# Retimed placement of the router and modulation steps among the attention units of batch 1

A Trainium2 kernel in raw Bass, reviewed for correctness before it was run.

## The reference

~~~python
import numpy as np
import jax
import jax.numpy as jnp
def _softmax(x, axis=-1):
    return jax.nn.softmax(x, axis=axis)
def _gelu(x):
    return jax.nn.gelu(x, approximate=True)
def _silu(x):
    return jax.nn.silu(x)
def _sigmoid(x):
    return jax.nn.sigmoid(x)
def _layernorm(x, axis=-1, eps=1e-05):
    m = jnp.mean(x, axis=axis, keepdims=True)
    v = jnp.var(x, axis=axis, keepdims=True)
    return (x - m) / jnp.sqrt(v + eps)
def _scatter_add(tgt, idx, src, axis=0):
    return tgt.at[idx].add(src)
def _segment_sum(src, seg, n):
    return jax.ops.segment_sum(src, seg, n)
kernel_name = 'mk_adaln_d1_jaxref_r8_6d157e'
def setup_inputs(seed: int=0):
    np.random.seed(seed)
    _w = jnp.asarray
    def _L0_attn_setup():
        import jax, jax.numpy as jnp
        import numpy as np
        import math
        HEADS = 16
        LN_EPS = 1e-05
        def _layernorm(x, w, b):
            mu = jnp.mean(x, axis=-1, keepdims=True)
            var = jnp.mean((x - mu) ** 2, axis=-1, keepdims=True)
            return (x - mu) * jax.lax.rsqrt(var + LN_EPS) * w + b
        key = jax.random.key(seed)
        ks = jax.random.split(key, 8)
        b, t, e = (2, 256, 128)
        s = e // HEADS
        sc = 1.0 / math.sqrt(e)
        inp = {'x': jax.random.normal(ks[0], (b, t, e), dtype=jnp.float32), 'Wk': jax.random.normal(ks[1], (e, e), dtype=jnp.float32) * sc, 'Wq': jax.random.normal(ks[2], (e, e), dtype=jnp.float32) * sc, 'Wv': jax.random.normal(ks[3], (e, e), dtype=jnp.float32) * sc, 'Wo': jax.random.normal(ks[4], (e, e), dtype=jnp.float32) * sc, 'bo': jnp.zeros((e,), dtype=jnp.float32), 'kln_w': jnp.ones((s,), dtype=jnp.float32), 'kln_b': jnp.zeros((s,), dtype=jnp.float32), 'qln_w': jnp.ones((s,), dtype=jnp.float32), 'qln_b': jnp.zeros((s,), dtype=jnp.float32)}
        return inp
    _L0_attn_in = _L0_attn_setup()
    def _L0_ffn_setup():
        import jax, jax.numpy as jnp
        import numpy as np
        MIN_EXPERT_CAPACITY = 4
        CAPACITY_FACTOR = 1.0
        def _moe_forward(x, router_w, w1, b1, w2, b2):
            B, S, D = x.shape
            E = router_w.shape[1]
            G = 1
            T = B * S
            C = max(int(round(CAPACITY_FACTOR * T / E)), MIN_EXPERT_CAPACITY)
            xt = x.reshape(G, T, D)
            logits = jnp.einsum('gtd,de->gte', xt, router_w)
            probs = jax.nn.softmax(logits, axis=-1)
            gate = jnp.max(probs, axis=-1)
            idx = jnp.argmax(probs, axis=-1)
            emask = jax.nn.one_hot(idx, E, dtype=x.dtype)
            pos = jnp.cumsum(emask, axis=1) * emask - 1.0
            pos = pos.astype(jnp.int32)
            slot = jax.nn.one_hot(pos, C, dtype=x.dtype)
            dispatch = emask[..., None] * slot
            combine = dispatch * gate[..., None, None]
            expert_inputs = jnp.einsum('gtd,gtec->gecd', xt, dispatch)
            h = jax.nn.relu(jnp.einsum('gecd,edf->gecf', expert_inputs, w1) + b1[None, :, None, :])
            expert_outputs = jnp.einsum('gecf,efd->gecd', h, w2) + b2[None, :, None, :]
            out = jnp.einsum('gecd,gtec->gtd', expert_outputs, combine)
            return out.reshape(B, S, D)
        key = jax.random.key(seed)
        k0, k1, k2, k3 = jax.random.split(key, 4)
        B, S, D, E, F = (4, 256, 128, 8, 512)
        x = jax.random.normal(k0, (B, S, D), dtype=jnp.float32)
        router_w = jax.random.normal(k1, (D, E), dtype=jnp.float32) * D ** (-0.5)
        w1 = jax.random.normal(k2, (E, D, F), dtype=jnp.float32) * D ** (-0.5)
        b1 = jnp.zeros((E, F), dtype=jnp.float32)
        w2 = jax.random.normal(k3, (E, F, D), dtype=jnp.float32) * F ** (-0.5)
        b2 = jnp.zeros((E, D), dtype=jnp.float32)
        return {'x': x, 'router_w': router_w, 'w1': w1, 'b1': b1, 'w2': w2, 'b2': b2}
    _L0_ffn_in = _L0_ffn_setup()
    _L0_c = _w((lambda *s: np.random.randn(*s).astype(np.float32) * 0.05)(2, 128))
    _L0_wmod = _w((lambda *s: np.random.randn(*s).astype(np.float32) * 0.05)(128, 6 * 128) * 128 ** (-0.5))
    _d = {'L0_attn_x': _L0_attn_in['x'], 'L0_attn_Wk': _L0_attn_in['Wk'], 'L0_attn_Wq': _L0_attn_in['Wq'], 'L0_attn_Wv': _L0_attn_in['Wv'], 'L0_attn_Wo': _L0_attn_in['Wo'], 'L0_attn_bo': _L0_attn_in['bo'], 'L0_attn_kln_w': _L0_attn_in['kln_w'], 'L0_attn_kln_b': _L0_attn_in['kln_b'], 'L0_attn_qln_w': _L0_attn_in['qln_w'], 'L0_attn_qln_b': _L0_attn_in['qln_b'], 'L0_ffn_router_w': _L0_ffn_in['router_w'], 'L0_ffn_w1': _L0_ffn_in['w1'], 'L0_ffn_b1': _L0_ffn_in['b1'], 'L0_ffn_w2': _L0_ffn_in['w2'], 'L0_ffn_b2': _L0_ffn_in['b2'], 'L0_c': _L0_c, 'L0_wmod': _L0_wmod}
    _x0 = _d['L0_attn_x']
    _d['L0_attn_x'] = jax.random.normal(jax.random.fold_in(jax.random.key(seed), 1), (2, 1024, 128), dtype=_x0.dtype)
    del _x0
    return _d
def reference(L0_attn_x, L0_attn_Wk, L0_attn_Wq, L0_attn_Wv, L0_attn_Wo, L0_attn_bo, L0_attn_kln_w, L0_attn_kln_b, L0_attn_qln_w, L0_attn_qln_b, L0_ffn_router_w, L0_ffn_w1, L0_ffn_b1, L0_ffn_w2, L0_ffn_b2, L0_c, L0_wmod):
    def _L0_attn_ref(x, Wk, Wq, Wv, Wo, bo, kln_w, kln_b, qln_w, qln_b):
        import jax, jax.numpy as jnp
        import numpy as np
        import math
        HEADS = 16
        LN_EPS = 1e-05
        def _layernorm(x, w, b):
            mu = jnp.mean(x, axis=-1, keepdims=True)
            var = jnp.mean((x - mu) ** 2, axis=-1, keepdims=True)
            return (x - mu) * jax.lax.rsqrt(var + LN_EPS) * w + b
        b, t, e = x.shape
        h = HEADS
        s = e // h
        scale = 1.0 / math.sqrt(s)
        k = (x @ Wk).reshape(b, t, h, s)
        q = (x @ Wq).reshape(b, t, h, s)
        v = (x @ Wv).reshape(b, t, h, s)
        k = _layernorm(k, kln_w, kln_b)
        q = _layernorm(q, qln_w, qln_b)
        dot = jnp.einsum('bqhs,bkhs->bhqk', q, k) * scale
        causal = jnp.tril(jnp.ones((t, t), dtype=bool))
        dot = jnp.where(causal, dot, -jnp.inf)
        attn = jax.nn.softmax(dot, axis=-1)
        out = jnp.einsum('bhqk,bkhs->bqhs', attn, v).reshape(b, t, e)
        return out @ Wo + bo
    def _L0_ffn_ref(x, router_w, w1, b1, w2, b2):
        import jax, jax.numpy as jnp
        import numpy as np
        MIN_EXPERT_CAPACITY = 4
        CAPACITY_FACTOR = 1.0
        def _moe_forward(x, router_w, w1, b1, w2, b2):
            B, S, D = x.shape
            E = router_w.shape[1]
            G = 1
            T = B * S
            C = max(int(round(CAPACITY_FACTOR * T / E)), MIN_EXPERT_CAPACITY)
            xt = x.reshape(G, T, D)
            logits = jnp.einsum('gtd,de->gte', xt, router_w)
            probs = jax.nn.softmax(logits, axis=-1)
            gate = jnp.max(probs, axis=-1)
            idx = jnp.argmax(probs, axis=-1)
            emask = jax.nn.one_hot(idx, E, dtype=x.dtype)
            pos = jnp.cumsum(emask, axis=1) * emask - 1.0
            pos = pos.astype(jnp.int32)
            slot = jax.nn.one_hot(pos, C, dtype=x.dtype)
            dispatch = emask[..., None] * slot
            combine = dispatch * gate[..., None, None]
            expert_inputs = jnp.einsum('gtd,gtec->gecd', xt, dispatch)
            h = jax.nn.relu(jnp.einsum('gecd,edf->gecf', expert_inputs, w1) + b1[None, :, None, :])
            expert_outputs = jnp.einsum('gecf,efd->gecd', h, w2) + b2[None, :, None, :]
            out = jnp.einsum('gecd,gtec->gtd', expert_outputs, combine)
            return out.reshape(B, S, D)
        return _moe_forward(x, router_w, w1, b1, w2, b2)
    x = L0_attn_x
    mod = (_silu(L0_c) @ L0_wmod).reshape(L0_c.shape[0], 6, 1, -1)
    sa, ca, ga, sb, cb, gb = (mod[:, 0], mod[:, 1], mod[:, 2], mod[:, 3], mod[:, 4], mod[:, 5])
    ga = (2 * (ga >= 0) - 1) * jnp.maximum(jnp.abs(ga), 0.25)
    gb = (2 * (gb >= 0) - 1) * jnp.maximum(jnp.abs(gb), 0.25)
    h = _layernorm(x, axis=-1) * (1 + ca) + sa
    x = x + ga * _L0_attn_ref(h, L0_attn_Wk, L0_attn_Wq, L0_attn_Wv, L0_attn_Wo, L0_attn_bo, L0_attn_kln_w, L0_attn_kln_b, L0_attn_qln_w, L0_attn_qln_b)
    h = _layernorm(x, axis=-1) * (1 + cb) + sb
    x = x + gb * _L0_ffn_ref(h, L0_ffn_router_w, L0_ffn_w1, L0_ffn_b1, L0_ffn_w2, L0_ffn_b2)
    return x
_drawn_inputs = setup_inputs
def setup_inputs(seed=0):
    import zlib
    import numpy as np
    out = dict(_drawn_inputs(seed))
    spreads = {'L0_attn_bo': (0.0, 0.294),
     'L0_attn_kln_w': (1.0, 0.6),
     'L0_attn_kln_b': (0.0, 2.0),
     'L0_attn_qln_w': (1.0, 0.6),
     'L0_attn_qln_b': (0.0, 2.0),
     'L0_ffn_b1': (0.0, 0.8),
     'L0_ffn_b2': (0.0, 0.8)}
    factors = {}
    for name, (base, spread) in spreads.items():
        noise = np.random.default_rng([zlib.crc32(name.encode()), seed]).standard_normal(out[name].shape)
        drawn = base * np.exp(spread * noise) if base else spread * noise
        out[name] = jnp.asarray(drawn.astype(out[name].dtype))
    for name, factor in factors.items():
        out[name] = (out[name] * factor).astype(out[name].dtype)
    return out
~~~

## The kernel before

This version passed the check below.

Parts that the change does not touch are left out, as marked.

~~~python
from contextlib import ExitStack
import concourse.bass as bass
from concourse import mybir
F32 = mybir.dt.float32
BF16 = mybir.dt.bfloat16
I32 = mybir.dt.int32
U32 = mybir.dt.uint32
ALU = mybir.AluOpType
ACT = mybir.ActivationFunctionType
AX = mybir.AxisListType
P = 128
EPS = 1e-5
NEG = -1e30
FAR = 1e6
Q_PART = [0, 0, 1, 0, 2, 1]
K_PART = [0, 1, 0, 2, 0, 1]
TERMS = len(Q_PART)
SAFE = 64.0
BF16_ONES = 1.0 + 0x3F80 / 2.0 ** 23
def adaln_block(nc, x, Wk, Wq, Wv, Wo, bo, kln_w, kln_b, qln_w, qln_b,
                router_w, w1, b1, w2, b2, c, wmod, out):
    B, T, D = x.shape
    HD = kln_w.shape[0]
    H = D // HD
    E = router_w.shape[1]
    F = w1.shape[2]
    FC = F // P
    NT = T // P
    TT = B * NT
    CAP = B * T // E
    NS = E * CAP
    SPE = CAP // P
    NP = H // 2
    SCALE = 1.0 / float(HD) ** 0.5
    XW = D + 4
    assert D == P and HD == 8 and E == 8 and NT == 8 and T * 4 == 8 * 512
    KM = 2 * TERMS * HD
    ON_POOL = (Q_PART.count(2) + K_PART.count(2))
    STACK_DMAS = [2 * TERMS - ON_POOL, 2 * TERMS]
    ALL_QUERIES = [[(0, 0, 4)], [(0, 4, 4)], [(1, 1, 3), (3, 3, 1)], [(1, 4, 4)],
                   [(2, 2, 2), (6, 6, 2)], [(2, 4, 4)], [(3, 4, 4)], [(4, 4, 4)], [(5, 5, 3), (7, 7, 1)]]
    FIRST_HALF = [[(0, 0, 4)], [(1, 1, 3), (3, 3, 1)], [(2, 2, 2)]]
    SECOND_HALF = [[(0, 4, 4)], [(1, 4, 4)], [(2, 4, 4)], [(3, 4, 4)], [(4, 4, 4)], [(5, 5, 3), (7, 7, 1)],
                   [(6, 6, 2)]]
    ROUNDS = ([(0, p, ALL_QUERIES, 0, NT) for p in range(NP)]
              + [(1, p, FIRST_HALF, 0, NT // 2) for p in range(NP)]
              + [(1, p, SECOND_HALF, NT // 2, NT // 2) for p in range(NP)])
    NR = len(ROUNDS)
    NU = [len(r[2]) for r in ROUNDS]
    FIRST = [sum(NU[:r]) for r in range(NR + 1)]
    WHERE = [(r, u) for r in range(NR) for u in range(NU[r])]
    TOTAL = len(WHERE)
    TOKEN_UNIT = {9: 4, 3: 1, 7: 5}
    def masked(n):
        r, u = WHERE[n]
        return any(j == i0 for j, i0, _ in ROUNDS[r][2][u])
    def width(n):
        r, u = WHERE[n]
        return sum(count for _, _, count in ROUNDS[r][2][u]) * P
    STAGES = TT // 4
    STEPS = ["turn", "project", "modulate", "turn_h", "logits", "counts"]
    ORDER = [(0, "turn"), (1, "turn"), (0, "project"), (0, "modulate"), (0, "turn_h"), (0, "logits"),
             (0, "counts"), (1, "project"), (1, "modulate"), (1, "turn_h"), (1, "logits"), (1, "counts"),
             (2, "turn"), (2, "project"), (2, "modulate"), (2, "turn_h"), (2, "logits"), (2, "counts")]
    ORDER += [(3, step) for step in STEPS]
    ON_PE = [step for step in ORDER if step[1] != "modulate"]
    SIDE = {(0, 2): ("parts", 0), (0, 6): ("parts", 1), (1, 2): ("parts", 2), (1, 6): ("parts", 3),
            (2, 2): ("rows", 0), (3, 2): ("bias", 0), (3, 6): ("bias", 1)}
    for item, at in zip(ORDER, ((9, 0), (15, 0), (15, 2), (16, 0), (17, 0), (17, 2), (17, 4), (18, 0), (18, 1),(19, 1), (19, 3), (19, 6), (20, 2), (20, 4), (21, 0), (21, 6), (22, 1), (22, 4))):
        SIDE[at] = item
    assert B == 2 and NT == 8 and STAGES == 4 and len(set(SIDE)) == len(SIDE)
    ROUTER_EXP = {(17, 5): 0, (20, 0): 1, (22, 5): 2}
    SCATTERS = {18: 3, 19: 1, 20: 3, 21: 1, 22: 2, 23: 2}
    UNITS = [(half, e) for half in range(SPE) for e in range(E)]
    GROUP = E // 2
    NY = 4
    assert SPE == 2
    xs_dram = nc.dram_tensor("dispatched", [NS, XW], F32, kind="Internal").ap()
    xl_dram = nc.dram_tensor("dispatched_last", [NS, XW], F32, kind="Internal").ap()
    out_rows = out.rearrange("b t d -> (b t) d")
    with ExitStack() as ctx:
        def sb(name, shape, dt=F32):
            return ctx.enter_context(nc.sbuf_tensor(name, shape, dt))
        def ps(name, shape):
            return ctx.enter_context(nc.psum_tensor(name, shape, F32))
        def sem(name):
            return ctx.enter_context(nc.semaphore(name))
        psS = [ps("psS0", [P, 2, 512]), ps("psS1", [P, 2, 512])]
        psO = [ps("psO0", [P, 512]), ps("psO1", [P, 512])]
        psN = ps("psN", [P, 512])
        psM = ps("psM", [P, 512])
        ident = sb("ident", [P, P])
        onesb = sb("onesb", [P, P], BF16)
        upper = sb("upper", [P, P], BF16)
        e8 = sb("e8", [HD, P])
        mask = sb("mask", [P, T])
        desc8 = sb("desc8", [P, NT, E])
        tokid = sb("tokid", [P, TT])
        zeros = sb("zeros", [P, XW * SPE])
        epsc = sb("epsc", [P, 1])
        warm = sb("warm", [P, 1])
        xt = sb("xt", [P, TT, D])
        wst = sb("wst", [P, 2, D])
        wmean = sb("wmean", [P, 2 * H])
        wcen = sb("wcen", [P, 2, D])
        wqk = sb("wqk", [P, 2, D])
        wv = sb("wv", [P, D])
        wo = sb("wo", [P, D])
        bob = sb("bob", [P, D])
        lnr = sb("lnr", [4, HD])
        lnb = sb("lnb", [1, 4, HD])
        crow = sb("crow", [B, D])
        wm = sb("wm", [P, 6 * D])
        rw = sb("rw", [P, E])
        b1r = sb("b1r", [E, F])
        ownr = sb("ownr", [1, 2, P])
        own = sb("own", [P, 2])
        cT = sb("cT", [P, B])
        silu = sb("silu", [P, 3, B])
        silub = sb("silub", [P, B, P])
        sT = sb("sT", [P, B])
        lnT = sb("lnT", [HD, 4])
        lncol = sb("lncol", [P, 4])
        b1c = sb("b1c", [P, FC, E])
        modc = sb("modc", [P, 2, B])
        modr = sb("modr", [P, B, 4, D])
        gsign = sb("gsign", [P, B, 2, D])
        wog = sb("wog", [P, B, D])
        bog = sb("bog", [P, B, D])
        bprod = sb("bprod", [1, 6, HD])
        bsum = sb("bsum", [1, 8])
        flag = sb("flag", [1, 1], I32)
        bst = sb("bst", [P, NT, 6])
        mv = sb("mv", [P, NT, 2])
        nw = sb("nw", [P, 4, NT])
        xn = sb("xn", [P, NT, D])
        hT = sb("hT", [P, T])
        sq = sb("sq", [P, 2, 512])
        var = sb("var", [P, 4, 64])
        std = sb("std", [P, 256])
        rstd = sb("rstd", [P, 256])
        qkn = sb("qkn", [P, NT, 2, D])
        qkf = sb("qkf", [P, 2, 512])
        res = sb("res", [P, 2, 512])
        parts = sb("parts", [P, 2, 3, T], BF16)
        stack = [sb(f"stack{b}", [P, 2, NP, T], BF16) for b in range(B)]
        qz = sb("qz", [P, 2, 2, T], BF16)
        mtmp = hT
        negm = qkf[:, :, :].rearrange("p n t -> p (n t)")[0:H, :]
        mres = res[:, :, :].rearrange("p n t -> p (n t)")[0:H, :]
        mparts = parts[:, :, :, :].rearrange("p a n t -> p (a n t)")[0:H, 0:3 * T].rearrange("p (n t) -> p n t", n=3)
        v9 = sb("v9", [P, TT, H, HD + 1])
        mx = sb("mx", [P, NT, H])
        NPB = 4
        pbuf = [sb(f"pbuf{i}", [P, 2, 512]) for i in range(NPB)]
        ots = sb("ots", [P, 2, 512])
        rl = sb("rl", [P, 2, NT, 2])
        attn = sb("attn", [P, NT, D])
        attnT = sb("attnT", [P, T])
        h2 = sb("h2", [P, NT, XW])
        h2T = attnT
        rt = sb("rt", [P, 4, NT, E])
        ro = sb("ro", [P, 8, NT])
        oh = sb("oh", [P, STAGES, 4, E], BF16)
        ohs32 = sb("ohs32", [P, 3, E])
        ohsum = sb("ohsum", [P, 3, E], BF16)
        slot = sb("slot", [P, TT], U32)
        w12 = stack[0][:, :, :, :].rearrange("p a h t -> p (a h t)").bitcast(F32)
        w1s = w12[:, 0:E * F].rearrange("p (e f) -> p e f", e=E)
        w2s = w12[:, E * F:2 * E * F].rearrange("p (e f) -> p e f", e=E)
        xe = sb("xe", [P, SPE, E, XW])
        xl = stack[1][:, :, :, :].rearrange("p a h t -> p (a h t)").bitcast(F32)[:, 0:SPE * E * XW].rearrange(
            "p (s e w) -> p s e w", s=SPE, e=E)
        back = sb("back", [P, SPE, E], U32)
        none = sb("none", [P, SPE, E])
        few = sb("few", [1, 2, E])
        late = sb("late", [1, 1], I32)
        xeT = sb("xeT", [P, 2, P])
        hid = qkn[:, :, :, :].rearrange("p t a d -> p (t a d)")[:, 0:2 * FC * P].rearrange("p (b f c) -> p b f c", b=2, f=FC)
        ye = sb("ye", [P, NY, D])
        yw = gsign[:, :, :, :].rearrange("p b i d -> p (b i) d")
        b2b = xn
        l_small = sem("l_small")
        l_wm = sem("l_wm")
        l_x = [sem(f"l_x{b}") for b in range(B)]
        l_qkv = sem("l_qkv")
        l_late = sem("l_late")
        l_ffn = sem("l_ffn")
        l_b2 = sem("l_b2")
        k_pool = sem("k_pool")
        c_T = sem("c_T")
        c_cp = sem("c_cp")
        c_exp = sem("c_exp")
        c_silu = sem("c_silu")
        c_mod = sem("c_mod")
        c_own = sem("c_own")
        c_modc = sem("c_modc")
        w_qk = sem("w_qk")
        v_ch = sem("v_ch")
        a_ch = sem("a_ch")
        g_ch = sem("g_ch")
        n_mv = sem("n_mv")
        n_std = sem("n_std")
        n_f = sem("n_f")
        n_a = sem("n_a")
        n_xn = sem("n_xn")
        n_T = sem("n_T")
        n_h = sem("n_h")
        q_mm = sem("q_mm")
        v_mm = sem("v_mm")
        v_cp = sem("v_cp")
        q_sq = sem("q_sq")
        q_var = sem("q_var")
        q_std = sem("q_std")
        q_n = sem("q_n")
        q_T = sem("q_T")
        q_f = sem("q_f")
        q_r = sem("q_r")
        q_2 = sem("q_2")
        q_3 = sem("q_3")
        k_st = [sem(f"k_st{b}") for b in range(B)]
        c_ep = sem("c_ep")
        c_mc = sem("c_mc")
        c_sb = sem("c_sb")
        c_mr = sem("c_mr")
        b_pe = sem("b_pe")
        b_v = sem("b_v")
        b_3 = sem("b_3")
        c_bs = sem("c_bs")
        c_bq = sem("c_bq")
        c_fl = sem("c_fl")
        m_ch = sem("m_ch")
        q_z0 = sem("q_z0")
        q_z = sem("q_z")
        st_d = [sem(f"st_d{b}") for b in range(B)]
        st_g = sem("st_g")
        v_set = sem("v_set")
        m_z = sem("m_z")
        m_mm = sem("m_mm")
        m_rd = sem("m_rd")
        m_T = sem("m_T")
        m_cp = sem("m_cp")
        m_p = sem("m_p")
        m_d = [sem(f"m_d{b}") for b in range(B)]
        s_mm = sem("s_mm")
        s_exp = sem("s_exp")
        s_mask = sem("s_mask")
        s_pv = sem("s_pv")
        o_cp = sem("o_cp")
        o_mm = sem("o_mm")
        o_n = sem("o_n")
        t_pe = sem("t_pe")
        t_v = sem("t_v")
        t_s = sem("t_s")
        t_l = sem("t_l")
        t_e = sem("t_e")
        z_d = sem("z_d")
        d_d = [sem(f"d_d{r}") for r in range(STAGES)]
        x_d = [sem(f"x_d{i}") for i in range(2 * SPE)]
        x_l = [sem(f"x_l{i}") for i in range(2 * SPE)]
        x_s = [sem(f"x_s{i}") for i in range(SPE)]
        x_n = sem("x_n")
        c_f2 = sem("c_f2")
        x_i = sem("x_i")
        x_T = sem("x_T")
        x_cp = sem("x_cp")
        h_mm = sem("h_mm")
        h_a = sem("h_a")
        h_v = sem("h_v")
# ... lines 270 to 274 left out
        K_POOL = 5
# ... lines 276 to 288 left out
        def _(sp):
# ... lines 290 to 306 left out
            def stack_shift(b):
                sp.wait_ge(m_p, 3 * (b + 1))
                for n in range(3):
                    at = KM + 2 * n
                    sp.dma_start(stack[b][at:at + 2, 0, :, :], mparts[:, n, :]).then_inc(m_d[b], 16)
            sp.wait_ge(k_st[0], 1)
            sp.wait_ge(q_r, 3)
# ... lines 314 to 339 left out
            def write_result(r):
                sp.wait_ge(t_v, ORDER.index((r, "project")) + 1)
                b, t0 = divmod(4 * r, NT)
                sp.dma_start(out[b].rearrange("(t p) d -> p t d", p=P)[:, t0:t0 + 4, :],
# ... lines 344 to 368 left out
        def _(pool):
# ... lines 370 to 413 left out
            def scatter(t):
                stage = t // 4
                if t % 4 == 0:
                    pool.wait_ge(t_v, ORDER.index((stage, "counts")) + 1)
                nc.gpsimd.indirect_dma_start(
                    out=(xl_dram if stage == STAGES - 1 else xs_dram)[:, :],
# ... lines 420 to 422 left out
            def mask_units():
                sent = 0
                for n in range(TOTAL):
                    r, u = WHERE[n]
                    if masked(n):
                        pool.wait_ge(s_exp, n + 1)
                        at = 0
                        for j, i0, count in ROUNDS[r][2][u]:
                            if j == i0:
                                v = pbuf[n % NPB][:, :, at:at + P]
                                ins = nc.gpsimd.affine_select(
                                    out=v, in_=v, compare_op=ALU.is_ge, fill=0.0, base=0,
                                    pattern=[[0, 2], [1, P]], channel_multiplier=-1)
                            at += count * P
                        ins.then_inc(s_mask, 1)
                    if u == NU[r] - 1 and r in SCATTERS:
# ... lines 439 to 576 left out
        def _(dve):
            chain = [0]
            V = nc.vector
# ... lines 580 to 859 left out
            def router(stage, step):
                index = ORDER.index((stage, step))
                b = stage // 2
                h0 = 4 * (stage % 2)
# ... lines 864 to 1048 left out
        def _(pe):
            T_ = nc.tensor
# ... lines 1051 to 1075 left out
            def project_qk(dst, t0):
                for t in range(2):
                    at = (t0 + t) * P
                    ins = T_.matmul(dst[:, 256 * t:256 * t + 256], hT[:, at:at + P],
                                    wqk[:, :, :].rearrange("p a d -> p (a d)"), start=True, stop=True)
                return ins
            def project_v(dst, t0):
                for t in range(4):
                    at = (t0 + t) * P
                    ins = T_.matmul(dst[:, P * t:P * t + P], hT[:, at:at + P], wv[:, :], start=True, stop=True)
                return ins
            def transpose_qk(dst, half, a):
# ... lines 1088 to 1165 left out
            def scores(n):
# ... lines 1167 to 1176 left out
                elif u == 0:
                    pe.wait_ge(q_z, r + 1)
                at = 0
                for j, i0, cnt in units[u]:
                    w = cnt * P
                    for g in range(2):
                        ins = T_.matmul(psS[n % 2][:, g, at:at + w], stack[b][:, 1, p, j * P:j * P + P],
                                        qz[:, r % 2, g, i0 * P:i0 * P + w], start=True, stop=True)
                    at += w
                ins.then_inc(s_mm, 1)
            def values(n):
# ... lines 1188 to 1192 left out
                if u == 0:
# ... lines 1194 to 1196 left out
                    if r >= 2:
                        pe.wait_ge(o_cp, r - 1)
                at = 0
                for j, i0, cnt in units[u]:
                    for par in range(2):
# ... lines 1202 to 1205 left out
                        for g in range(2):
                            r0 = 64 * par + 32 * g
                            src = pbuf[n % NPB][:, g, :].rearrange("p (t c) -> p t c", c=P)
                            a0 = at // P + tiles[0] - i0
                            dst = psO[r % 2][r0:r0 + HD + 1, tiles[0] // 2 * P:(tiles[0] // 2 + k) * P]
                            ins = T_.matmul(dst, v9[:, b * NT + j, 2 * p + g, :],
                                            src[:, a0:a0 + 2 * k - 1:2, :],
                                            start=(u == 0), stop=(u == len(units) - 1), skip_group_check=True,
                                            tile_position=(0, r0))
                    at += cnt * P
                ins.then_inc(s_pv, 1)
            def to_tokens(n):
# ... lines 1218 to 1226 left out
            def router(stage, step):
# ... lines 1228 to 1230 left out
                h0 = 4 * (stage % 2)
                index = ORDER.index((stage, step))
                if index:
                    pe.wait_ge(t_v, index)
# ... lines 1235 to 1242 left out
                if step == "project":
                    pe.wait_ge(c_modc, 2)
                    for t in range(4):
                        at = (h0 + t) * P
                        ins = T_.matmul(psM[:, P * t:P * t + P], attnT[:, at:at + P], wog[:, b, :],
                                        start=True, stop=True)
                if step == "logits":
                    for t in range(4):
                        at = (h0 + t) * P
                        ins = T_.matmul(psM[:, E * t:E * t + E], h2T[:, at:at + P], rw[:, :],
                                        start=True, stop=True)
                if step == "counts":
# ... lines 1255 to 1337 left out
            def outputs(n):
# ... lines 1339 to 1341 left out
                if n < 2:
                    pe.wait_ge(t_v, len(ORDER))
                else:
                    pe.wait_ge(y_cp, n - 1)
# ... lines 1346 to 1357 left out
_INS = ["L0_attn_x", "L0_attn_Wk", "L0_attn_Wq", "L0_attn_Wv", "L0_attn_Wo", "L0_attn_bo", "L0_attn_kln_w",
        "L0_attn_kln_b", "L0_attn_qln_w", "L0_attn_qln_b", "L0_ffn_router_w", "L0_ffn_w1", "L0_ffn_b1",
        "L0_ffn_w2", "L0_ffn_b2", "L0_c", "L0_wmod"]
def kernel(**inputs):
# ... lines 1362 to 1367 left out
    for name in _INS:
        a = _np.ascontiguousarray(inputs[name])
        arrays[f"in_{name}"] = a
        args.append(nc.dram_tensor(f"in_{name}", a.shape, _mybir.dt.from_np(a.dtype), kind="ExternalInput").ap())
    shape = inputs["L0_attn_x"].shape
    args.append(nc.dram_tensor("out_0", shape, _mybir.dt.float32, kind="ExternalOutput").ap())
# ... lines 1374 to 1377 left out
~~~

## The change

The second half of the block (projection, modulation, routing and slot counting for each group of four token tiles) is interleaved with the attention units of the second batch through the `SIDE` table. This version moves seven of the eighteen placed steps by one or two units. Stage 0's `turn_h`, `logits` and `counts` start sooner. Stage 1's `modulate` gets a unit of slack after `project`, and stage 2's `turn_h` and `logits` are spread evenly through round 22. The order of the steps and all buffers and semaphores stay as they were, so the aim is fewer stalls between the tensor and vector engines.

~~~diff
--- before.py
+++ after.py
@@ -65,9 +65,9 @@
     ORDER += [(3, step) for step in STEPS]
     ON_PE = [step for step in ORDER if step[1] != "modulate"]
     SIDE = {(0, 2): ("parts", 0), (0, 6): ("parts", 1), (1, 2): ("parts", 2), (1, 6): ("parts", 3),
             (2, 2): ("rows", 0), (3, 2): ("bias", 0), (3, 6): ("bias", 1)}
-    for item, at in zip(ORDER, ((9, 0), (15, 0), (15, 2), (16, 0), (17, 0), (17, 2), (17, 4), (18, 0), (18, 1),(19, 1), (19, 3), (19, 6), (20, 2), (20, 4), (21, 0), (21, 6), (22, 1), (22, 4))):
+    for item, at in zip(ORDER, ((9, 0), (15, 0), (15, 2), (16, 0), (16, 6), (17, 1), (17, 3), (18, 0), (18, 2),(19, 1), (19, 3), (19, 6), (20, 2), (20, 4), (21, 0), (22, 0), (22, 2), (22, 4))):
         SIDE[at] = item
     assert B == 2 and NT == 8 and STAGES == 4 and len(set(SIDE)) == len(SIDE)
     ROUTER_EXP = {(17, 5): 0, (20, 0): 1, (22, 5): 2}
     SCATTERS = {18: 3, 19: 1, 20: 3, 21: 1, 22: 2, 23: 2}
~~~

## The check

The check is the build for the chip, then a run in the instruction-level simulator with its race detector on. The run must end, and the outputs must be finite and agree with the reference within bounds. The ways it can end:

A. it passes
B. a data race: two accesses to the same memory (SBUF, PSUM or DRAM) that nothing orders, a PSUM bank conflict among them
C. a semaphore race: a wait that different increments can meet, or an increment or clear that is not ordered with a wait and can change what the wait sees
D. deadlock or hang: instructions wait on each other for ever, whether the build finds the cycle, the simulator stops, or the run times out
E. NaN or inf turns up in an output or on the way
F. wrong values: finite, but they differ from the reference by more than the check allows
G. a read of memory that was never written or still holds another tile's data, or an access out of bounds
H. the build refuses the kernel: no space, an operand or instruction that the hardware rules do not allow, or a check of the builder such as low-precision accumulation
I. the chip stops the program with an error

## The review, before the run

Only the tuple zipped with `ORDER` changes. `ORDER`, `ON_PE`, `ROUTER_EXP`, `SCATTERS` and all visible waits stay the same.

**Table integrity.** `zip` would silently drop items if the lengths differed. `ORDER[:18]` covers stages 0 to 2 and the tuple has 18 positions, so nothing is lost. The assertion `len(set(SIDE)) == len(SIDE)` on a dict can never fail, so collisions need a check by hand. The new keys are (9,0), (15,0), (15,2), (16,0), (16,6), (17,1), (17,3), (18,0), (18,2), (19,1), (19,3), (19,6), (20,2), (20,4), (21,0), (22,0), (22,2), (22,4). All are distinct, and none meets the seven early keys in rounds 0 to 3.

**Unit ranges.** Rounds 8 to 15 have 3 units and rounds 16 to 23 have 7. Every key exists, so no step is skipped and `t_v` still reaches 18 before stage 3.

**Order.** In global units the moved keys become 102, 104, 106, 112, 138 and 140; `(18,0)` stays at 110 and `(22,4)` at 142. The sequence stays increasing in `ORDER`, so `pe.wait_ge(t_v, index)` always waits for a step placed earlier.

**psM.** PE writes it per router step, after the vector engine has finished the previous step (`if index: pe.wait_ge(t_v, index)`). The chain does not depend on position, so it is safe.

**attnT / h2T, one buffer.** Stage 0's `turn_h` rewrites columns 0..511 after stage 0's `project`. Stage 1's columns 512..1023 are disjoint. Stage 2's `turn` at (20,2) comes after stage 0's `logits`. The step order protects all of these and is unchanged.

**attn.** It is read by the `turn` steps at (9,0), (15,0) and (20,2), none of which moved.

**h2, slot and scatters.** Pool waits on `t_v >= ORDER.index((stage, "counts")) + 1`. Stage 0's counts now finish at (17,3), ahead of the scatters at the end of round 18. Stage 2's counts stay at (22,4), with scatters at the end of round 22. Stage 2's `modulate`, which reuses the first half of `h2`, stays at (21,0). Safe.

**Steps at a round boundary.** `turn_h` at (16,6) sits at the end of round 16, and round 17's first scores wait on `q_z`. A bad order there could deadlock. The passing version already had `turn_h` at (21,6) and `counts` at (19,6), both last units of 7-unit rounds. The shape is proven.

**Other precedents.** Stage 2's new (22,0), (22,2), (22,4) with exp at (22,5) repeats stage 0's old pattern of 0, 2, 4 and 5. `logits` at unit 1 with exp at unit 5 was stage 2's old pattern. `modulate` at (18,2) has no PE part and only needs `project` at (18,0).

**Least trusted place: stage 0's `counts` at (17,3) against `ROUTER_EXP` at (17,5).** In the passing version every exp sat one unit after its counts. Now the gap is two (units 106 and 108). If the vector engine's counts step waits for that exp to form the gate, it is held while ScalarE works through units 106 and 107, and perhaps 108.

ScalarE needs scores up to 108. `psS[n % 2]` has two buffers, so scores(108) needs only exp(106). `values` waits on `o_cp` only at `u == 0`, and the next such point is unit 110. Masks for units 107 and 108 come from Pool, which has no scatter wait before round 18.

`TOKEN_UNIT` puts `to_tokens` at unit 5 of these rounds. It could block PE only if it precedes scores(108) and its copy out of psO is made at unit 4. With scores issued at least a unit ahead, scores(108) is already out. The cycle does not close on the visible code, but the loop bodies are not shown.

**Logits before exp.** Stage 0 gives 104 before 108, and stage 2 gives 140 before 143. Both hold.

**Numerics, shapes, dtypes, allocation.** Nothing changes. The same instructions run on the same operands in a different interleaving.

Chances: A 0.89, B 0.03, C 0.01, D 0.05, E 0.003, F 0.007, G 0.005, H 0.003, I 0.002.

Forecast: A.

## The result

The version passed the check.

## An earlier try

An earlier version of this change deadlocked:

~~~text
DeadlockException: Deadlock detected!
simulate(): machine quiescent with 28 timeline(s) still parked — deadlock:
  core 0 I-144: parked on SemWait { wait: SyncWait { sync_type: semaphore, id: 174, ant_name: Some("t_v"), wait_mode: sem_ge_imm, wait_value: Some(8), wait_reg: None }, receive_overhead_ns: 0 }
  core 0 I-2569: parked on SemWait { wait: SyncWait { sync_type: semaphore, id: 173, ant_name: Some("t_pe"), wait_mode: sem_ge_imm, wait_value: Some(4), wait_reg: None }, receive_overhead_ns: 7 }
  core 0 I-2571: parked on DeviceAcquire { device: Engine { engine: DVE, component: WAIT_STAGE }, role: OTHER, parts: DeviceParts { mask: 65535, mode: 0 } }
  core 0 I-2572: parked on DeviceAcquire { device: Engine { engine: DVE, component: WAIT_STAGE }, role: OTHER, parts: DeviceParts { mask: 65535, mode: 0 } }
  core 0 I-2574: parked on DeviceAcquire { device: Engine { engine: DVE, component: WAIT_STAGE }, role: OTHER, parts: DeviceParts { mask: 65535, mode: 0 } }
  core 0 I-389: parked on SemWait { wait: SyncWait { sync_type: semaphore, id: 167, ant_name: Some("s_exp"), wait_mode: sem_ge_imm, wait_value: Some(108), wait_reg: None }, receive_overhead_ns: 35 }
[cut]
~~~

From that version to this one:

~~~diff
--- before.py
+++ after.py
@@ -60,19 +60,19 @@
     STAGES = TT // 4
     STEPS = ["turn", "project", "modulate", "turn_h", "logits", "counts"]
     ORDER = [(0, "turn"), (1, "turn"), (0, "project"), (0, "modulate"), (0, "turn_h"), (0, "logits"),
              (0, "counts"), (1, "project"), (1, "modulate"), (1, "turn_h"), (1, "logits"), (1, "counts"),
              (2, "turn"), (2, "project"), (2, "modulate"), (2, "turn_h"), (2, "logits"), (2, "counts")]
     ORDER += [(3, step) for step in STEPS]
     ON_PE = [step for step in ORDER if step[1] != "modulate"]
     SIDE = {(0, 2): ("parts", 0), (0, 6): ("parts", 1), (1, 2): ("parts", 2), (1, 6): ("parts", 3),
             (2, 2): ("rows", 0), (3, 2): ("bias", 0), (3, 6): ("bias", 1)}
-    for item, at in zip(ORDER, ((9, 0), (15, 0), (15, 2), (15, 4), (16, 6), (17, 1), (17, 3), (18, 0), (18, 1),(19, 1), (19, 3), (19, 6), (20, 2), (20, 4), (21, 0), (21, 6), (22, 1), (22, 4))):
+    for item, at in zip(ORDER, ((9, 0), (15, 0), (15, 2), (16, 0), (16, 6), (17, 1), (17, 3), (18, 0), (18, 2),(19, 1), (19, 3), (19, 6), (20, 2), (20, 4), (21, 0), (22, 0), (22, 2), (22, 4))):
         SIDE[at] = item
     assert B == 2 and NT == 8 and STAGES == 4 and len(set(SIDE)) == len(SIDE)
     ROUTER_EXP = {(17, 5): 0, (20, 0): 1, (22, 5): 2}
     SCATTERS = {18: 3, 19: 1, 20: 3, 21: 1, 22: 2, 23: 2}
     UNITS = [(half, e) for half in range(SPE) for e in range(E)]
     GROUP = E // 2
     NY = 4
     assert SPE == 2
     xs_dram = nc.dram_tensor("dispatched", [NS, XW], F32, kind="Internal").ap()
~~~

## Why

The change moves six entries of the position tuple and leaves `ORDER`, the waits and the buffers alone. Three properties of the table have to hold.

**Every key must name a unit that exists.** Rounds 0 to 7 have 9 units, rounds 8 to 15 use `FIRST_HALF` with 3, and rounds 16 to 23 use `SECOND_HALF` with 7. All eighteen positions fall inside these ranges, so all eighteen steps are emitted.

The earlier try decides how much this matters. It placed stage 0's `modulate` at (15, 4), and round 15 has units 0 to 2 only. That is its only position found neither in the version before nor in this one, and both of those passed. Its other three differences from this version, (18, 1), (21, 6) and (22, 1), are positions of the earlier passing table.

The parked rows fit a skipped step. Stage 0's `modulate` has index 3 in `ORDER`, and `turn_h` has index 4. Before them come `turn`, `turn` and `project`, which bring `t_v` and `t_pe` to 3 if each step posts once.

At (16, 6) PE reaches `turn_h` and first executes `pe.wait_ge(t_v, index)` with index 4; its `t_pe` post, in lines left out, would come after that wait. The vector engine, with no `modulate` in its stream, goes from `project` to its own `turn_h`. There it waits for `t_pe` to reach 4, which is the row of I-2569, and its `t_v` post, also in lines left out, would come after that wait. So PE waits for the vector engine and the vector engine waits for PE.

Other rows agree. `t_v` at 8 is the value `write_result` needs for stage 1, since `ORDER.index((1, "project"))` is 7. `s_exp` at 108 is the value `pool.wait_ge(s_exp, n + 1)` needs for unit 107, which is (17, 4), the first masked unit after (16, 6). PE's own row is not among those printed.

In this version `modulate` is back at (16, 0), unit 96, with `turn_h` after it at unit 102. The fourth `t_v` post is therefore in the vector stream ahead of the step that needs it.

**The keys must rise in the order of `ORDER`.** The moved ones are units 102, 104, 106, 112, 138 and 140, and the whole list still rises. A step with work on PE, placed before its predecessor, would make PE wait for a post that lies later in the vector stream; that variant was not run.

**The keys must be distinct, and the tuple must have eighteen entries.** Both hold. The assertion `len(set(SIDE)) == len(SIDE)` compares a dict's keys with themselves and cannot fail, so neither a duplicate nor (15, 4) would trip it. The earlier try did get as far as `simulate()`. With a shorter tuple, `zip` would silently drop further entries of `ORDER`; not run.

**Shared buffers.** `psM`, and `h2T` which is `attnT`, are ordered by the step chain `pe.wait_ge(t_v, index)`, not by the unit. Stage 2's `turn` stays at (20, 2), after stage 0's `logits` at (17, 1). The race detector reported nothing.

**Stage 0's `counts`, two units before its exponential.** `counts` is now at (17, 3) while `ROUTER_EXP` stays at (17, 5). The run shows that this gap does not close a cycle. Whether `counts` on the vector engine waits for that exponential at all lies in lines left out.

The evidence does not show whether the new placement is faster, nor how far any position could still move.

## On a chip

A chip may interleave the engines differently, and then, between engines, only the semaphore waits protect shared places such as `psM`. The Trainium skill's page "PSUM — Partial Sum Buffer" says that two engines on one bank and quadrant at once raise an error instead of stalling. That the step chain prevents this rests on the PE wait shown and on vector-engine waits and posts in lines left out; nothing shown comes from a chip.

## The review in hindsight

The forecast was right. The step that decided it was "Unit ranges", which set the 3 units of rounds 8 to 15 and the 7 of rounds 16 to 23 against the keys and concluded "Every key exists, so no step is skipped". The same step rejects the earlier try at sight, since (15, 4) is outside round 15. The "Order" and "Table integrity" steps supplied the rest, "Order" by tying each PE wait on `t_v` to a step placed earlier.

There is one real flaw, in the intent written beside the review: it says "moves seven of the eighteen placed steps", but six moved, each by one unit, and the review's own list has six units. The boundary position (16, 6) was closed by analogy, "The shape is proven", because the loop bodies are left out; the run bears it out. The remark that the assertion "can never fail" was sound.

## What to carry to other kernels

When a schedule is a table of (round, unit) keys looked up by a loop, check each key against the number of units its round really has. A key outside that range drops the step without a word, and the next step that counts on its semaphore post can then deadlock. Check also that the keys rise in the order the semaphore chain expects, and that any assertion over the table is able to fail. Comparing a failed table with two passing ones, position by position, can isolate the one entry that is in neither.
